# A change to a kernel

A Trainium2 kernel in raw Bass. Each change is traced through the code before it is run; then its result is given, and at the end why.

## The inputs

The reference program's inputs, by name, type and shape:

~~~text
L0_attn_x: float32 [4, 512, 128]
L0_attn_norm_w: float32 [128]
L0_attn_norm_b: float32 [128]
L0_attn_in_proj_w: float32 [772, 128]
L0_attn_conv_w: float32 [512, 4]
L0_attn_conv_b: float32 [512]
L0_attn_dt_bias: float32 [4]
L0_attn_A_log: float32 [4]
L0_attn_D: float32 [4]
L0_attn_rms_w: float32 [256]
L0_attn_out_proj_w: float32 [128, 256]
L0_ffn_gate_w: float32 [8, 128]
L0_ffn_w1: float32 [8, 128, 128]
L0_ffn_b1: float32 [8, 128]
L0_ffn_w2: float32 [8, 128, 128]
L0_ffn_b2: float32 [8, 128]
L0_ffn_w3: float32 [8, 128, 128]
L0_ffn_b3: float32 [8, 128]
L0_ffn_sw1: float32 [256, 128]
L0_ffn_sw2: float32 [256, 128]
L0_ffn_sw3: float32 [128, 256]
L0_c: float32 [4, 128]
L0_wmod: float32 [128, 768]
L1_attn_W_q: float32 [128, 128]
L1_attn_W_k: float32 [128, 128]
L1_attn_W_v: float32 [128, 128]
L1_attn_W_o: float32 [128, 128]
L1_ffn_Wr: float32 [128, 8]
L1_ffn_W1: float32 [8, 128, 512]
L1_ffn_W2: float32 [8, 512, 128]
L1_c: float32 [4, 128]
L1_wmod: float32 [128, 768]
~~~

## The kernel

This version passes the check below. Parts that the changes do not touch are left out, as marked.

~~~python
from contextlib import ExitStack
import concourse.bass as bass
from concourse import mybir
F32 = mybir.dt.float32
BF16 = mybir.dt.bfloat16
ALU = mybir.AluOpType
ACT = mybir.ActivationFunctionType
AX_X = mybir.AxisListType.X
P = 128
B, S, D = 4, 512, 128
TPB = S // P
NT = B * TPB
NTOK = B * S
# ... lines 14 to 18 left out
NH, DK = 16, 8
QG = NH // 4
# ... lines 21 to 27 left out
NEG = -1e30
# ... lines 29 to 43 left out
def offsets(fields):
    out, at = {}, 0
# ... lines 46 to 49 left out
def adaln_kernel(nc, x_in, mixw_in, moe0_in, attn_in, moe1_in, const_in, b3_in, bconst_in, kones_in, out, stop=9):
    with ExitStack() as ctx:
# ... lines 52 to 54 left out
        def sem(name):
            if name not in sems:
                sems[name] = ctx.enter_context(nc.semaphore(name))
            return sems[name]
        ps = ctx.enter_context(nc.psum_tensor("ps", [P, 8, 512], F32))
# ... lines 60 to 72 left out
        ident, identb = w["ident"], w["identb"]
        x = sb("x", [P, NT, D])
        xn = sb("xn", [P, NT, D])
        hT = sb("hT", [P, NTOK])
        siluc = sb("siluc", [P, 8])
        modT = sb("modT", [P, 6, 2, B])
        mod0 = sb("mod0", [P, B, 3 * D])
# ... lines 80 to 149 left out
        ar.at = later
        qaug = ar.take(2 * 8 * S, BF16).rearrange("p (k a t) -> p k a t", k=2, a=8)
        kaug = ar.take(2 * NH * S, BF16).rearrange("p (k a t) -> p k a t", k=2, a=NH)
        va = ar.take(2 * TPB * NH * 32).rearrange("p (k t h d) -> p k t h d", k=2, t=TPB, h=NH)
        used = Area(packed["moe0"], offsets(PACKS["moe0"])[1])
        ropet = used.take(4 * S).rearrange("p (k t) -> p k t", k=4)
        qk = used.take(2 * S).rearrange("p (k t) -> p k t", k=2)
        junk = used.take(2 * S, BF16).rearrange("p (k t) -> p k t", k=2)
        pc = ar.take(6 * S, BF16).rearrange("p (a i t) -> p a i t", a=2, i=3)
        pt = ar.take(3 * 2 * S).rearrange("p (k a t) -> p k a t", k=3, a=2)
        mx = ar.take(2 * 16).rearrange("p (k q j) -> p k q j", k=2, q=4)
        mres = ar.take(16).rearrange("p (q j) -> p q j", q=4)
        mpc = ar.take(2 * 48, BF16).rearrange("p (k q j i) -> p k q j i", k=2, q=4, j=4)
        mT = ar.take(2 * S, BF16).rearrange("p (k t) -> p k t", k=2)
        used = Area(packed["mixw"], offsets(PACKS["mixw"])[1])
        ot = used.take(S)
        rden = ar.take(16).rearrange("p (q j) -> p q j", q=4)
        at = ar.take(TPB * D).rearrange("p (q h d) -> p q h d", q=TPB, h=NH)
        aT = used.take(S)
        ao = used.take(S)
        ar.at = later
# ... lines 171 to 183 left out
        posu = sb("posu", [P, NT], mybir.dt.uint32)
        slots_x = nc.dram_tensor("slots_x", (NBLK * P, D), F32, kind="Internal").ap()
        slots_y = nc.dram_tensor("slots_y", (NBLK * P, D), F32, kind="Internal").ap()
        qkd = nc.dram_tensor("qk_parts", (B, 2, P, 3, S), BF16, kind="Internal").ap()
# ... lines 188 to 195 stand in the diff
            sp.dma_start(packed["mixw"][:, :], mixw_in).then_inc(sem("ld_mixw"), 16)
            sp.dma_start(packed["const"][:, :], const_in).then_inc(sem("ld_const"), 16)
            sp.dma_start(bconst[:, :], bconst_in).then_inc(sem("ld_bconst"), 16)
            sp.dma_start(packed["moe0"][:, :], moe0_in).then_inc(sem("ld_moe0"), 16)
            sp.dma_start(packed["attn"][:, :], attn_in).then_inc(sem("ld_attn"), 16)
            sp.wait_ge(sem("pool_const"), 3)
            sp.dma_start(slots_x.rearrange("(j p) d -> p j d", p=P), zeros[:, :].unsqueeze(1)
                         .to_broadcast([P, NBLK, D])).then_inc(sem("slots_clear"), 16)
            if stop >= 2:
                sp.wait_ge(sem("x1"), NT)
                sp.dma_start(b3f[:, :], b3_in.rearrange("p e d -> p (e d)")).then_inc(sem("ld_b3"), 16)
                sp.dma_start(packed["moe1"][:, :], moe1_in).then_inc(sem("ld_moe1"), 16)
            if stop >= 3:
# ... lines 209 to 230 stand in the diff
                    if g == 0 and b >= 2:
                        sp.wait_ge(sem("pv"), 32 * (b - 1))
# ... lines 233 to 240 stand in the diff
                sp.wait_ge(sem("stored"), 16)
                return
            sp.wait_ge(sem("scattered"), 16 * NT)
            slots = slots_x.rearrange("(j p) d -> p j d", p=P)
            for c, js in enumerate(BLOCK_GROUPS):
                sp.dma_start(xb[:, js, :], slots[:, js, :]).then_inc(sem(f"ld_blocks{c}"), 16)
            slots = slots_y.rearrange("(j p) d -> p j d", p=P)
            for c, js in enumerate(BLOCK_GROUPS):
                sp.wait_ge(sem("pr"), DENSE + js.stop)
                sp.dma_start(slots[:, js, :], ys[:, js, :]).then_inc(sem("ys_out"), 16)
            for b in range(B):
                sp.wait_ge(sem("x4"), b + 1)
                ts = slice(TPB * b, TPB * (b + 1))
                sp.dma_start(out[:, ts, :], x[:, ts, :]).then_inc(sem("stored"), 16)
            sp.wait_ge(sem("stored"), 16 * B)
        def ln_stats(v, k, src, b):
            for t in range(TPB * b, TPB * (b + 1)):
                v.bn_stats(st[:, k, t, :], src[:, t, :]).then_inc(sem("ln_stats"), 1)
# ... lines 259 to 262 left out
        def ln_rstd(pool, k, b):
# ... lines 264 to 267 left out
            pool.tensor_scalar(rs[:, k, ts], mv[:, k, ts, 1], EPS, None, ALU.add).then_inc(sem("ln_var"), 1)
            pool.wait_ge(sem("ln_var"), B * k + b + 1)
            pool.tensor_tensor(rs[:, k, ts], rs[:, k, ts], neghalf[:, ts], ALU.pow).then_inc(sem("ln_rstd"), 1)
        def ln_apply(v, k, src, dst, b):
            v.wait_ge(sem("ln_rstd"), B * k + b + 1)
            for t in range(TPB * b, TPB * (b + 1)):
                v.tensor_scalar(dst[:, t, :], src[:, t, :], mv[:, k, t, 0:1], rs[:, k, t:t + 1],
                                ALU.subtract, ALU.mult).then_inc(sem("ln_out"), 1)
        @block.gpsimd
        def _(pool):
# ... lines 278 to 288 left out
            for i in range(NT + 3):
# ... lines 290 to 298 left out
                    pool.tensor_tensor(Dx[:, k], x3, w["D"].unsqueeze(2).to_broadcast([P, HEADS, HP]),
                                       ALU.mult).then_inc(sem("Dx"), 1)
# ... lines 301 to 306 left out
                if 0 <= i - 2 < NT:
                    t = i - 2
                    pool.wait_ge(sem("ssq"), t + 1)
                    pool.tensor_scalar(rr[:, t:t + 1], ssq[:, t:t + 1], 1.0 / DI, EPS, ALU.mult,
                                       ALU.add).then_inc(sem("msq"), 1)
# ... lines 312 to 314 left out
                if 0 <= i - 3:
                    t = i - 3
                    pool.wait_ge(sem("o_gated"), t + 1)
                    pool.tensor_tensor(x[:, t, :], x[:, t, :], o[:, t % 2, :], ALU.add).then_inc(sem("x1"), 1)
# ... lines 319 to 327 left out
            def step(ins):
                m[0] += 1
                ins.then_inc(sem("b3_step"), 1)
                pool.wait_ge(sem("b3_step"), m[0])
            step(pool.memset(b3p[:, :, :], 0.0))
            step(pool.tensor_copy(b3c[:, 0], b3f[:, :]))
            step(pool.tensor_tensor(b3r[:, :], b3f[:, :], b3c[:, 0], ALU.subtract))
            step(pool.tensor_copy(b3c[:, 1], b3r[:, :]))
            step(pool.tensor_tensor(b3c[:, 2], b3r[:, :], b3c[:, 1], ALU.subtract))
            for i in range(3):
                rows = slice(32 * (i + 1), 32 * (i + 2))
                step(pool.tensor_copy(b3p[rows].rearrange("p e d -> p (e d)"), b3c[rows, i]))
            for i in range(32):
                n, e = divmod(i, E0)
# ... lines 342 to 345 left out
                else:
                    pool.wait_ge(sem("yacc"), i)
                    pool.tensor_tensor(yacc[:, ts], yacc[:, ts], pr[:, i % 2, :], ALU.add).then_inc(sem("yacc"), 1)
# ... lines 349 to 353 left out
            pool.memset(kaug[:, :, :, :], 0.0).then_inc(sem("kaug_clear"), 1)
            pool.memset(va[:, :, :, :, :], 0.0).then_inc(sem("va_clear"), 1)
            pool.wait_ge(sem("va_clear"), 1)
            pool.memset(va[:, :, :, :, DK:DK + 1], 1.0).then_inc(sem("va_clear"), 1)
# ... lines 358 to 372 stand in the diff
            if stop > 3:
                for b in range(B):
                    ln_rstd(pool, 4, b)
                pool.wait_ge(sem("posu"), 1)
# ... lines 377 to 387 left out
        def _(act):
            act.wait_ge(sem("ld_mixw"), 16)
            act.activation(siluc[:, :], w["cT"], ACT.Silu).then_inc(sem("siluc"), 1)
            for b in range(B):
                act.wait_ge(sem("ln_rstd"), b + 1)
                for t in range(TPB * b, TPB * (b + 1)):
                    act.activation(h[:, t, :], x[:, t, :], ACT.Identity, bias=nmean[:, t:t + 1])\
                        .then_inc(sem("h_centered"), 1)
                for t in range(TPB * b, TPB * (b + 1)):
                    act.wait_ge(sem("h_centered"), t + 1)
                    act.activation(h[:, t, :], h[:, t, :], ACT.Identity, scale=rs[:, 0, t:t + 1])\
                        .then_inc(sem("h_normed"), 1)
            for b in range(B):
                act.wait_ge(sem("mod0_ps"), b + 1)
                act.activation(mod0[:, b, :], ps[:, 1 + b, 0:384], ACT.Identity).then_inc(sem("mod0"), 1)
            for b in range(B):
                act.wait_ge(sem("mod1_ps"), b + 1)
                act.activation(mod1[:, b, :], ps[:, MOD1_BANK[b], :], ACT.Identity).then_inc(sem("mod0"), 1)
            for b in range(B):
                act.wait_ge(sem("xnT_ps"), b + 1)
                act.activation(hT[:, b * S:(b + 1) * S], ps[:, 6 + b % 2, :], ACT.Identity,
                               scale=w["norm_w"], bias=w["norm_b"]).then_inc(sem("hT"), 1)
            def to_tokens(b):
                for c in range(3):
                    m = 3 * b + c
                    act.wait_ge(sem("xs_ps"), m + 1)
                    src = ps[:, 6 + m % 2, :].rearrange("p (t d) -> p t d", t=TPB)
                    ts = slice(TPB * b, TPB * (b + 1))
                    dst = xs[:, ts, c * P:(c + 1) * P] if c < 2 else Bt[:, ts, :]
                    act.activation(dst, src, ACT.Identity).then_inc(sem("xs_tok"), 1)
# ... lines 418 to 450 left out
            for i in range(NT + 2):
# ... lines 452 to 460 left out
                if 0 <= i - 2:
# ... lines 462 to 465 left out
                    act.activation(yT[:, k].rearrange("p a s -> p (a s)"), ps[:, 6, k * 256:(k + 1) * 256],
                                   ACT.Identity).then_inc(sem("yT"), 1)
                    if t >= 1:
                        act.wait_ge(sem("ssq"), t)
                    act.activation(ysq[:, :], y[:, k, :], ACT.Square, accum_out=ssq[:, t:t + 1])\
# ... lines 471 to 473 left out
            def hT_evac(k, layer, scale, bias):
                for b in range(B):
                    act.wait_ge(sem("xnT_ps"), B * (k - 1) + b + 1)
                    act.activation(hT[:, b * S:(b + 1) * S], ps[:, 6 + b % 2, :], ACT.Identity,
                                   scale=modT[:, scale, layer, b:b + 1], bias=modT[:, bias, layer, b:b + 1])\
                        .then_inc(sem("hT"), 1)
# ... lines 480 to 482 left out
            for i in range(32):
                n, e = divmod(i, E0)
# ... lines 485 to 492 left out
                act.activation(s3[:, i % 2, :], ps[:, 4 + i % 2, :], ACT.Identity).then_inc(sem("s3"), 1)
# ... lines 494 to 496 left out
                    act.wait_ge(sem("sg"), j - 1)
                else:
                    act.wait_ge(sem("p2_ps"), 31 + j)
                act.activation(gT[:, j % 2, :], ps[:, 2 + j % 2, :], ACT.Silu).then_inc(sem("sh"), 1)
# ... lines 501 to 515 stand in the diff
                k = u % 2
                act.wait_ge(sem("st_ps"), u + 1)
                if u >= 3:
# ... lines 519 to 532 stand in the diff
                act.wait_ge(sem("xnT_ps"), B * 3 + b + 1)
                act.activation(hT[:, b * S:(b + 1) * S], ps[:, 6 + b % 2, :], ACT.Identity).then_inc(sem("hT"), 1)
            act.wait_ge(sem("top_diff"), 1)
            act.activation(rt[:, 10, :, 0], rt[:, 9, :, 0], ACT.Exp).then_inc(sem("top_exp"), 1)
# ... lines 537 to 542 left out
        def _(v):
# ... lines 544 to 551 left out
            def step(ins):
                n[0] += 1
                ins.then_inc(sem("mod_step"), 1)
                v.wait_ge(sem("mod_step"), n[0])
            step(v.tensor_copy(modT[:, :, :, :].rearrange("p c l b -> p (c l b)"), ps[:, 0, 0:48]))
            g = modT[:, 2:6:3].rearrange("p i l b -> p i (l b)")
            step(v.tensor_scalar(guard_tmp[:, 0], g, 0.0, -0.5, ALU.is_ge, ALU.add))
            step(v.scalar_tensor_tensor(out=guard_tmp[:, 1], in0=g, scalar=-1.0, in1=g, op0=ALU.mult, op1=ALU.max))
            step(v.scalar_tensor_tensor(out=g, in0=guard_tmp[:, 1], scalar=0.25, in1=guard_tmp[:, 0], op0=ALU.max,
                                        op1=ALU.mult))
            v.tensor_scalar(g, g, 2.0, None, ALU.mult).then_inc(sem("modT"), 1)
            v.tensor_scalar(modT[:, 1:5:3], modT[:, 1:5:3], 1.0, None, ALU.add).then_inc(sem("modT"), 1)
            for i in range(B + 3):
                if i < B:
                    b, ts = i, slice(TPB * i, TPB * (i + 1))
                    v.wait_ge(sem("h_normed"), TPB * (b + 1))
                    v.wait_ge(sem("mod0"), b + 1)
                    v.tensor_tensor(h[:, ts, :], h[:, ts, :], mod0[:, b, D:2 * D].unsqueeze(1)
                                    .to_broadcast([P, TPB, D]), ALU.mult).then_inc(sem("h_scaled"), 1)
                if 0 <= i - 1 < B:
                    b, ts = i - 1, slice(TPB * (i - 1), TPB * i)
                    v.wait_ge(sem("h_scaled"), b + 1)
                    v.tensor_tensor(h[:, ts, :], h[:, ts, :], mod0[:, b, 0:D].unsqueeze(1)
                                    .to_broadcast([P, TPB, D]), ALU.add).then_inc(sem("h"), 1)
# ... lines 576 to 583 left out
            def softplus():
# ... lines 585 to 610 left out
                for m, ins in enumerate(chain):
                    v.wait_ge(sem("dt_step"), m + 1)
                    ins().then_inc(sem("dt_step"), 1)
# ... lines 614 to 644 left out
            for i in range(NT + 3):
# ... lines 646 to 670 left out
                if 0 <= i - 1 < NT and 0 < (i - 1) % TPB < TPB - 1:
# ... lines 672 to 676 left out
                    v.tensor_tensor(prev[:, k], prev[:, k], stp, ALU.add).then_inc(sem("prev"), 1)
# ... lines 678 to 681 left out
                if 0 <= t < NT:
# ... lines 683 to 689 left out
                    v.tensor_tensor(y3, yd, Dx[:, k], ALU.add).then_inc(sem("y_a"), 1)
                    if c > 0:
                        v.tensor_tensor(Yo[:, :, :], yo, bc(eact[:, 0, t, :]), ALU.mult).then_inc(sem("y_b"), 1)
                if u >= 0:
# ... lines 694 to 697 left out
                    v.scalar_tensor_tensor(out=o[:, l, :], in0=ps[:, 7, P * (1 + l):P * (2 + l)],
                                           scalar=rr[:, u:u + 1], in1=h[:, u, :], op0=ALU.mult,
                                           op1=ALU.add).then_inc(sem("o_sum"), 1)
                if 0 <= t < NT:
                    v.wait_ge(sem("y_a"), t + 1)
                    if c > 0:
                        v.wait_ge(sem("y_b"), 2 * (3 * b + c - 1) + 1)
                        v.tensor_tensor(y3, y3, Yo[:, :, :], ALU.add).then_inc(sem("y_b"), 1)
# ... lines 706 to 725 left out
            def rstep(ins):
                nr[0] += 1
                ins.then_inc(sem("route"), 1)
# ... lines 729 to 741 left out
            v.tensor_tensor(q[0], logits, bc8(one[2]), ALU.subtract).then_inc(sem("gate_shifted"), 1)
# ... lines 743 to 771 left out
            def product(i):
# ... lines 773 to 777 left out
                v.scalar_tensor_tensor(out=pr[:, i % 2, :], in0=ps[:, 6 + i % 2, :], scalar=w["b2"][:, e:e + 1],
                                       in1=s3[:, i % 2, :], op0=ALU.add, op1=ALU.mult).then_inc(sem("pr"), 1)
# ... lines 780 to 793 left out
            for n in range(B):
# ... lines 795 to 797 left out
                v.tensor_tensor(yacc[:, ts], yacc[:, ts], ps[:, Z_BANK[n], :], ALU.add).then_inc(sem("y0_sum"), 1)
# ... lines 799 to 801 left out
            for n in range(B):
                tt = slice(TPB * n, TPB * (n + 1))
                v.wait_ge(sem("y0T_ps"), n + 1)
                v.tensor_tensor(x[:, tt, :], x[:, tt, :], ps[:, 4 + n % 2, :].rearrange("p (t d) -> p t d", t=TPB),
                                ALU.add).then_inc(sem("x2"), 1)
            if stop == 2:
                return
            for b in range(B):
                v.wait_ge(sem("x2"), b + 1)
                ln_stats(v, 3, x, b)
# ... lines 812 to 912 stand in the diff
                return
            for b in range(B):
                v.wait_ge(sem("x3"), b + 1)
                ln_stats(v, 4, x, b)
                ln_moments(v, 4, b)
            for b in range(B):
                ln_apply(v, 4, x, xn, b)
                ts = slice(TPB * b, TPB * (b + 1))
                for i, op in ((2, ALU.mult), (1, ALU.add)):
# ... lines 922 to 935 left out
            rstep(v.tensor_tensor_scan(flat[1], w["segment"], flat[0], 0.0, ALU.mult, ALU.add))
            rstep(v.tensor_tensor(d[2], d[1][:, :, NT - 1:NT].to_broadcast([P, E1, NT]),
                                  w["full"].unsqueeze(1).to_broadcast([P, E1, NT]), ALU.is_gt))
            rstep(v.tensor_reduce(nblk[:, 0, :].unsqueeze(2), d[2], AX_X, ALU.add))
            rstep(v.tensor_tensor_scan(nblk[:, 1, :], ones[:, 0:E1], nblk[:, 0, :], 0.0, ALU.mult, ALU.add))
            rstep(v.tensor_tensor(nblk[:, 2, :], nblk[:, 1, :], nblk[:, 0, :], ALU.subtract))
            rstep(v.tensor_tensor(d[3], d[1], d[0], ALU.subtract))
            rstep(v.scalar_tensor_tensor(out=d[4], in0=nblk[:, 2, :].unsqueeze(2).to_broadcast([P, E1, NT]),
                                         scalar=float(P), in1=d[3], op0=ALU.mult, op1=ALU.add))
            rstep(v.tensor_tensor(d[4], d[4], rank, ALU.add))
            rstep(v.tensor_tensor(d[5], d[4], q[5].rearrange("p t e -> p e t"), ALU.mult))
            rstep(v.tensor_reduce(pos, d[5].rearrange("p e t -> p t e"), AX_X, ALU.add))
            v.tensor_scalar(posu[:, :], pos[:, :, 0], -1.0, None, ALU.add).then_inc(sem("posu"), 1)
# ... lines 949 to 955 left out
            v.tensor_tensor(rt[:, 9, :, 0], rt[:, 8, :, 0], rt[:, 2, :, 0], ALU.subtract).then_inc(sem("top_diff"), 1)
# ... lines 957 to 977 left out
            for b in range(B):
# ... lines 979 to 985 left out
                v.tensor_tensor(x[:, ts, :], x[:, ts, :], yt[:, ts, :], ALU.add).then_inc(sem("x4"), 1)
        @block.tensor
        def _(pe):
# ... lines 989 to 1002 left out
            for b in range(B):
                if b == 3:
                    pe.wait_ge(sem("mod0"), 1)
                for n, c in enumerate((2, 3, 4, 5)):
                    mm = pe.matmul(ps[:, MOD1_BANK[b], n * D:(n + 1) * D], modT[:, c, 1, b:b + 1].to_broadcast([P, P]),
                                   ident, start=True, stop=True)
                mm.then_inc(sem("mod1_ps"), 1)
            def transposes(k, b):
                pe.wait_ge(sem("ln_out"), NT * (k - 1) + TPB * (b + 1))
                if b >= 2:
                    pe.wait_ge(sem("hT"), B * (k - 1) + b - 1)
# ... lines 1014 to 1016 left out
            pe.wait_ge(sem("mod0"), 2 * B)
# ... lines 1018 to 1031 left out
            for b in range(B):
                pe.wait_ge(sem("hT"), b + 1)
# ... lines 1034 to 1046 left out
                if b == 0:
                    pe.wait_ge(sem("hT"), B)
# ... lines 1049 to 1126 left out
            def logits(k, weights, name):
                for b in range(B):
                    pe.wait_ge(sem("hT"), B * (k - 1) + b + 1)
# ... lines 1130 to 1187 left out
            def shared_out(j):
                n, i = divmod(j, 2)
# ... lines 1190 to 1194 left out
            for j in range(8):
                n, i = divmod(j, 2)
# ... lines 1197 to 1200 left out
                pe.matmul(ps[:, 2 + j % 2, :], w["sw1"][:, i * P:(i + 1) * P], hT[:, ts], start=True,
                          stop=True).then_inc(sem("sa_ps"), 1)
                pe.matmul(ps[:, 4 + j % 2, :], w["sw2"][:, i * P:(i + 1) * P], hT[:, ts], start=True,
# ... lines 1204 to 1207 left out
            for n in range(B):
# ... lines 1209 to 1211 left out
                for i in range(TPB):
                    mm = pe.transpose(ps[:, 4 + n % 2, i * P:(i + 1) * P], yacc[:, n * S + i * P:n * S + (i + 1) * P],
                                      ident)
                mm.then_inc(sem("y0T_ps"), 1)
            if stop == 2:
                return
            pe.wait_ge(sem("ld_attn"), 16)
            pe.wait_ge(sem("y0"), B)
            for b in range(B):
# ... lines 1221 to 1240 stand in the diff
                                   stop=True)
# ... lines 1242 to 1258 stand in the diff
                mm.then_inc(sem("ring_ps"), 1)
            def scores_T(u):
                s, i = divmod(u, 8)
                b, g = divmod(s, QG)
                kt, jp = 3 - i // 2, i % 2
                n = S - kt * P
                if i == 0:
                    pe.wait_ge(sem(f"m_rows{s % 2}"), 32 * (s // 2 + 1))
                if u >= 2:
                    pe.wait_ge(sem("probs"), u - 1)
                for hh in range(2):
                    bank = 4 + 2 * (u % 2) + hh
                    pe.matmul(ps[:, bank, 0:P], identb, w["causal"], start=True, stop=True)
                    mm = pe.matmul(ps[:, bank, 0:n], kaug[0:KM, b % 2, 4 * g + 2 * jp + hh, kt * P:(kt + 1) * P],
# ... lines 1273 to 1279 stand in the diff
                n = S - kt * P
                if i == 0 and s >= 1:
                    pe.wait_ge(sem("ot"), s)
                pe.wait_ge(sem("probs"), u + 1)
                pe.wait_ge(sem("va"), b + 1)
                for hh in range(2):
                    j = 2 * jp + hh
                    mm = pe.matmul(ps[32 * j:32 * j + 32, 3, kt * P:S], va[:, b % 2, kt, 4 * g + j, :],
                                   pt[:, u % 3, hh, 0:n], start=(kt == 3), stop=True, skip_group_check=True)
# ... lines 1289 to 1329 stand in the diff
            pe.wait_ge(sem("probs"), 128)
            pe.wait_ge(sem("ld_moe1"), 16)
            for b in range(B):
                pe.wait_ge(sem("h4"), b + 1)
# ... lines 1334 to 1341 left out
            for i in range(-1, NBLK + 2):
                if 0 <= i + 1 < NBLK:
                    j = i + 1
                    for c, js in enumerate(BLOCK_GROUPS):
# ... lines 1346 to 1349 left out
                    pe.transpose(ps[:, 2 + j % 2, 0:P], xb[:, j, :], ident).then_inc(sem("xT_ps"), 1)
# ... lines 1351 to 1358 left out
                if 0 <= i - 1 < NBLK:
# ... lines 1360 to 1363 left out
                    for q in range(4):
                        mm = pe.transpose(ps[:, 4 + j % 2, q * P:(q + 1) * P], gs[:, j % 2, q * P:(q + 1) * P], ident)
# ... lines 1366 to 1377 left out
def shape_constants():
# ... lines 1379 to 1384 left out
    cos = np.cos(ang)[:, d // 2].T
    sin = np.sin(ang)[:, d // 2].T * np.where(d % 2 == 0, -1.0, 1.0)[:, None]
    mask = np.zeros((P, 4 * P), np.float32)
# ... lines 1388 to 1412 left out
def lay_out(i):
    import numpy as np
    a = {k: np.asarray(v) for k, v in i.items()}
    def rows(v):
# ... lines 1417 to 1470 left out
~~~

## The check

Each version is built for the chip and then run in the instruction-level simulator with its race detector on. The run must end, and the outputs must be finite and agree with the reference within bounds. A version can fail by a data race, a semaphore race, a deadlock, NaN or inf, wrong values, a read of memory that it has not written, or a refusal by the build. The simulator fills memory that was never written with NaN and refuses most reads of bytes that still belong to an earlier tile. The race detector takes semaphore waits and drains, with what follows from them, as order. Queue order serves between TensorE's matmuls and transposes, except in the row-tile case below; on another engine it does not order a compute instruction's write after an earlier compute instruction's read, whatever the distance. It also counts as data races, when nothing orders them, two engines on one PSUM bank and 32-partition quadrant, reads included; two matmuls from different row tiles of one tiling mode into one bank and quadrant; and two Pool instructions in which different Q7 cores both read or both write the same 16 partitions, the cores being counted from each operand's start partition. A wait on an engine's compute instruction covers its earlier compute instructions. Most reads of SBUF or PSUM bytes last written under another tensor's name are refused, padding included.

## Change 1, to the kernel above

~~~diff
--- before.py
+++ after.py
@@ -188,8 +188,36 @@
         block = ctx.enter_context(nc.Block())
         FINAL = {1: NT, 2: B, 3: B, 9: B}
         BLOCK_GROUPS = [slice(j, min(j + 6, NBLK)) for j in range(0, NBLK, 6)]
-        def modrow(i):
-            return mod0[:, :, i * D:(i + 1) * D]
+        RING = 3
+        ring = []
+        def first_pass_unit(i):
+            return 3 - i // 4, i % 4
+        def ring_projection(b, j):
+            ring.append(((("rope", b, j), ("rope", 4 * b + j + 1)) if j < 4 else (("va", b), ("va", b + 1))))
+        for b in (0, 1):
+            for j in range(5):
+                ring_projection(b, j)
+        for it in range(-2, 17):
+            for i in range(8):
+                if it + 2 < 16:
+                    for n in (2 * i, 2 * i + 1):
+                        ring.append((("mx", it + 2, n), ("mx", 16 * (it + 2) + n + 1)))
+                if i == 2 and 0 <= it + 1 < 16:
+                    ring.append((("mT", it + 1), ("mT", it + 2)))
+                if i == 3 and 0 <= it - 1:
+                    ring.append((("oT", it - 1), ("at", it)))
+                if i == 5 and it >= 4 and it % 4 == 0:
+                    ring.append((("aT", it // 4 - 1), ("aT", it // 4)))
+                if i == 7 and it >= 4 and it % 4 == 0:
+                    ring.append((("ao", it // 4 - 1), ("ao", it // 4)))
+                if it in (2, 6) and i % 2 == 0:
+                    ring_projection((it + 6) // 4, i // 2)
+                if it in (4, 8) and i == 6:
+                    ring_projection((it + 4) // 4, 4)
+        ring_at = {item: n for n, (item, _) in enumerate(ring)}
+        def ring_read(engine, *item):
+            engine.wait_ge(sem("ring_ps"), ring_at[item] + 1)
+            return ring_at[item] % RING
         @block.sync
         def _(sp):
             sp.dma_start(x[:, :, :], x_in).then_inc(sem("ld_x"), 16)
@@ -209,22 +237,24 @@
                 sp.wait_ge(sem("kaug_clear"), 1)
                 for k in range(2):
                     sp.dma_start(kaug[KR:KM, k, :, :], kones_in).then_inc(sem("k_ones"), 16)
-                def relayout(b):
-                    sp.wait_ge(sem("parts"), 2 * (b + 1))
-                    for a in range(2):
-                        sp.dma_start(qkd[b, a], pc[:, a]).then_inc(sem("parts_out"), 16)
-                    sp.wait_ge(sem("parts_out"), 32 * (b + 1))
-                    if b >= 2:
+                def parts_out(b, a):
+                    sp.wait_ge(sem("parts"), 2 * b + a + 1)
+                    sp.dma_start(qkd[b, a], pc[:, a]).then_inc(sem("parts_out"), 16)
+                def relayout(b, a):
+                    sp.wait_ge(sem("parts_out"), 16 * (2 * b + a + 1))
+                    if b >= 2 and a == 0:
                         sp.wait_ge(sem("pv"), 8 * 4 * (b - 1))
                     for hh in range(2):
                         for c in range(PIECES):
                             rows = slice((hh * PIECES + c) * DK, (hh * PIECES + c + 1) * DK)
-                            for a, (dst, part) in enumerate(((qaug[rows, b % 2, :, :], (0, 0, 0, 1, 1, 2)[c]),
-                                                             (kaug[rows, b % 2, hh::2, :], (0, 1, 2, 0, 1, 0)[c]))):
-                                src = qkd[b, a, :, part, :].rearrange("(r h d) t -> h d r t", h=2, d=DK)[hh]
-                                sp.dma_start(dst, src).then_inc(sem(f"aug{b % 2}"), 16)
-                relayout(0)
-                relayout(1)
+                            part = ((0, 0, 0, 1, 1, 2), (0, 1, 2, 0, 1, 0))[a][c]
+                            dst = kaug[rows, b % 2, hh::2, :] if a else qaug[rows, b % 2, :, :]
+                            src = qkd[b, a, :, part, :].rearrange("(r h d) t -> h d r t", h=2, d=DK)[hh]
+                            sp.dma_start(dst, src).then_inc(sem(f"aug{b % 2}"), 16)
+                for b in range(2):
+                    for a in range(2):
+                        parts_out(b, a)
+                        relayout(b, a)
                 for s in range(NT):
                     sp.wait_ge(sem("mT"), s + 1)
                     b, g = divmod(s, QG)
@@ -233,8 +263,11 @@
                     for i in range(2):
                         sp.dma_start(qaug[KR:KM, b % 2, 2 * g + i, :], mT[6 * i:6 * i + 6, s % 2, :])\
                             .then_inc(sem(f"m_rows{s % 2}"), 16)
-                    if s in (5, 9):
-                        relayout((s - 1) // 4 + 1)
+                    if s in (4, 8):
+                        parts_out(s // 4 + 1, 0)
+                        parts_out(s // 4 + 1, 1)
+                        relayout(s // 4 + 1, 0)
+                        relayout(s // 4 + 1, 1)
             if stop < 9:
                 sp.wait_ge(sem("x_final"), FINAL[stop])
                 sp.dma_start(out, x[:, :, :]).then_inc(sem("stored"), 16)
@@ -358,15 +391,19 @@
             for b in range(B):
                 ln_rstd(pool, 3, b)
             for b in range(B):
-                for a in range(2):
-                    i = 2 * b + a
+                for i in (2 * b, 2 * b + 1):
+                    a = i % 2
                     pool.wait_ge(sem("rope"), 2 * (i + 1))
                     if i >= 2:
                         pool.wait_ge(sem("parts"), i - 1)
                     pool.tensor_tensor(qk[:, a, :], ropet[:, 2 * a, :], ropet[:, 2 * a + 1, :], ALU.add)\
                         .then_inc(sem("qk"), 1)
+                for i in (2 * b, 2 * b + 1):
+                    a = i % 2
                     pool.wait_ge(sem("part_hi"), i + 1)
                     pool.tensor_tensor(qk[:, a, :], qk[:, a, :], pc[:, a, 0, :], ALU.subtract).then_inc(sem("res"), 1)
+                for i in (2 * b, 2 * b + 1):
+                    a = i % 2
                     pool.wait_ge(sem("part_mid"), i + 1)
                     pool.tensor_tensor(pc[:, a, 2, :], qk[:, a, :], pc[:, a, 1, :], ALU.subtract)\
                         .then_inc(sem("parts"), 1)
@@ -501,15 +538,14 @@
             if stop == 2:
                 return
             hT_evac(3, 1, 1, 0)
-            def parts(b):
-                for a in range(2):
-                    i = 2 * b + a
-                    act.wait_ge(sem("qk"), i + 1)
-                    if b >= 1:
-                        act.wait_ge(sem("parts_out"), 32 * b)
-                    act.activation(pc[:, a, 0, :], qk[:, a, :], ACT.Identity).then_inc(sem("part_hi"), 1)
-                    act.wait_ge(sem("res"), i + 1)
-                    act.activation(pc[:, a, 1, :], qk[:, a, :], ACT.Identity).then_inc(sem("part_mid"), 1)
+            def part_hi(b, a):
+                act.wait_ge(sem("qk"), 2 * b + a + 1)
+                if b >= 1:
+                    act.wait_ge(sem("parts_out"), 16 * (2 * b - 1 + a))
+                act.activation(pc[:, a, 0, :], qk[:, a, :], ACT.Identity).then_inc(sem("part_hi"), 1)
+            def part_mid(b, a):
+                act.wait_ge(sem("res"), 2 * b + a + 1)
+                act.activation(pc[:, a, 1, :], qk[:, a, :], ACT.Identity).then_inc(sem("part_mid"), 1)
             def probs(u):
                 kt = 3 - (u % 8) // 2
                 n = S - kt * P
@@ -519,14 +555,35 @@
                     act.wait_ge(sem("pv"), u - 2)
                 act.activation(pt[:, u % 3, :, 0:n], ps[:, 4 + 2 * k:6 + 2 * k, 0:n], ACT.Exp,
                                scale=ATT_SCALE).then_inc(sem("probs"), 1)
-            parts(0)
-            parts(1)
-            for it in range(-2, 16):
-                if it in (4, 8):
-                    parts(it // 4 + 1)
-                if it >= 0:
-                    for i in range(8):
+            for b in range(2):
+                for a in range(2):
+                    part_hi(b, a)
+                for a in range(2):
+                    part_mid(b, a)
+            for it in range(-2, 17):
+                for i in range(8):
+                    if 0 <= it < 16:
                         probs(8 * it + i)
+                    if i == 0 and it >= 1:
+                        s = it - 1
+                        act.wait_ge(sem("pv"), 8 * (s + 1))
+                        if s >= 1:
+                            act.wait_ge(sem("at"), s)
+                        act.activation(ot[:, :], ps[:, 3, :], ACT.Identity).then_inc(sem("ot"), 1)
+                    if i == 2 and 0 <= it + 1 < 16:
+                        s = it + 1
+                        k = ring_read(act, "mT", s)
+                        if s >= 2:
+                            act.wait_ge(sem(f"m_rows{s % 2}"), 32 * (s // 2))
+                        act.activation(mT[0:12, s % 2, :], ps[0:12, k, 0:256].bitcast(BF16), ACT.Identity)\
+                            .then_inc(sem("mT"), 1)
+                    if i == 5 and it >= 4 and it % 4 == 0:
+                        k = ring_read(act, "aT", it // 4 - 1)
+                        act.activation(aT[:, :], ps[:, k, :], ACT.Identity).then_inc(sem("aT"), 1)
+                    if it in (3, 7) and i in (1, 2):
+                        part_hi((it + 5) // 4, i - 1)
+                    if it in (3, 7) and i in (4, 5):
+                        part_mid((it + 5) // 4, i - 4)
             if stop == 3:
                 return
             for b in range(B):
@@ -812,101 +869,89 @@
                 ln_moments(v, 3, b)
             for b in range(B):
                 ln_apply(v, 3, x, xn, b)
-            ring = [0]
-            def ring_wait():
-                ring[0] += 1
-                v.wait_ge(sem("ring_ps"), ring[0])
-                return (ring[0] - 1) % 2
-            def projections(b):
-                for a in range(2):
-                    for half, table in enumerate(("cos", "sin")):
-                        k = ring_wait()
-                        if b >= 1:
-                            v.wait_ge(sem("qk"), 2 * (b - 1) + a + 1)
-                        v.tensor_tensor(ropet[:, 2 * a + half, :], ps[:, k, :], w[table], ALU.mult)\
-                            .then_inc(sem("rope"), 1)
-                k = ring_wait()
+            def rope(b, j):
+                k = ring_read(v, "rope", b, j)
+                if b >= 1:
+                    v.wait_ge(sem("qk"), 2 * (b - 1) + j // 2 + 1)
+                v.tensor_tensor(ropet[:, j, :], ps[:, k, :], w[("cos", "sin")[j % 2]], ALU.mult)\
+                    .then_inc(sem("rope"), 1)
+            def values(b):
+                k = ring_read(v, "va", b)
                 v.wait_ge(sem("va_clear"), 2)
                 if b >= 2:
                     v.wait_ge(sem("pv"), 32 * (b - 1))
                 v.tensor_copy(va[:, b % 2, :, :, 0:DK], ps[:, k, :].rearrange("p (t h d) -> p t h d", t=TPB, h=NH))\
                     .then_inc(sem("va"), 1)
-            def maxima(s):
-                def unit(i):
-                    qt, j = divmod(i, 4)
-                    n = P * (qt + 1)
-                    k = ring_wait()
-                    if i == 0 and s >= 2:
-                        v.wait_ge(sem("m_parts"), 4 * (s - 1))
-                    if 16 * s + i >= 2:
-                        v.wait_ge(sem("mx"), 16 * s + i - 1)
-                    v.tensor_tensor_reduce(out=junk[:, i % 2, 0:n], in0=ps[:, k, 0:n], in1=w["mask"][:, (3 - qt) * P:4 * P],
-                                           scale=1.0, scalar=3 * NEG, op0=ALU.add, op1=ALU.max,
-                                           accum_out=mx[:, s % 2, qt, j:j + 1]).then_inc(sem("mx"), 1)
-                return unit
-            def max_parts(s):
+            def maximum(s, i):
+                qt, j = first_pass_unit(i)
+                n = P * (qt + 1)
+                k = ring_read(v, "mx", s, i)
+                if i == 0 and s >= 2:
+                    v.wait_ge(sem("m_parts"), 4 * (s - 1))
+                if 16 * s + i >= 2:
+                    v.wait_ge(sem("mx"), 16 * s + i - 1)
+                v.tensor_tensor_reduce(out=junk[:, i % 2, 0:n], in0=ps[:, k, 0:n], in1=w["mask"][:, (3 - qt) * P:4 * P],
+                                       scale=1.0, scalar=3 * NEG, op0=ALU.add, op1=ALU.max,
+                                       accum_out=mx[:, s % 2, qt, j:j + 1]).then_inc(sem("mx"), 1)
+            def max_parts(s, step):
                 k = s % 2
-                v.wait_ge(sem("mx"), 16 * (s + 1))
-                v.tensor_scalar(mpc[:, k, :, :, 0], mx[:, k], -1.0, None, ALU.mult).then_inc(sem("m_parts"), 1)
-                v.wait_ge(sem("m_parts"), 4 * s + 1)
-                v.scalar_tensor_tensor(out=mres[:, :, :], in0=mx[:, k], scalar=-1.0, in1=mpc[:, k, :, :, 0],
-                                       op0=ALU.mult, op1=ALU.subtract).then_inc(sem("m_parts"), 1)
-                v.wait_ge(sem("m_parts"), 4 * s + 2)
-                v.tensor_copy(mpc[:, k, :, :, 1], mres[:, :, :]).then_inc(sem("m_parts"), 1)
-                v.wait_ge(sem("m_parts"), 4 * s + 3)
-                v.tensor_tensor(mpc[:, k, :, :, 2], mres[:, :, :], mpc[:, k, :, :, 1], ALU.subtract)\
-                    .then_inc(sem("m_parts"), 1)
-            def mT_evac(s):
-                k = ring_wait()
-                if s >= 2:
-                    v.wait_ge(sem(f"m_rows{s % 2}"), 32 * (s // 2))
-                v.tensor_copy(mT[0:12, s % 2, :], ps[0:12, k, 0:256].bitcast(BF16)).then_inc(sem("mT"), 1)
-            def o_evac(s):
-                v.wait_ge(sem("pv"), 8 * (s + 1))
-                if s >= 1:
-                    v.wait_ge(sem("oT_ps"), s)
-                v.tensor_copy(ot[:, :], ps[:, 3, :]).then_inc(sem("ot"), 1)
+                if step == 0:
+                    v.wait_ge(sem("mx"), 16 * (s + 1))
+                else:
+                    v.wait_ge(sem("m_parts"), 4 * s + step)
+                if step == 0:
+                    ins = v.tensor_scalar(mpc[:, k, :, :, 0], mx[:, k], -1.0, None, ALU.mult)
+                elif step == 1:
+                    ins = v.scalar_tensor_tensor(out=mres[:, :, :], in0=mx[:, k], scalar=-1.0, in1=mpc[:, k, :, :, 0],
+                                                 op0=ALU.mult, op1=ALU.subtract)
+                elif step == 2:
+                    ins = v.tensor_copy(mpc[:, k, :, :, 1], mres[:, :, :])
+                else:
+                    ins = v.tensor_tensor(mpc[:, k, :, :, 2], mres[:, :, :], mpc[:, k, :, :, 1], ALU.subtract)
+                ins.then_inc(sem("m_parts"), 1)
             def o_norm(s):
                 b, g = divmod(s, QG)
-                o4 = ps[:, 2, :].rearrange("p (q j d) -> p q j d", q=4, j=4)
-                v.wait_ge(sem("oT_ps"), s + 1)
+                k = ring_read(v, "oT", s)
+                o4 = ps[:, k, :].rearrange("p (q j d) -> p q j d", q=4, j=4)
                 if s >= 1:
                     v.wait_ge(sem("at"), s)
                 v.reciprocal(rden[:, :, :], o4[:, :, :, DK]).then_inc(sem("rden"), 1)
                 v.wait_ge(sem("rden"), s + 1)
                 if g == 0 and b >= 1:
-                    v.wait_ge(sem("aT_ps"), b)
+                    v.wait_ge(sem("aT"), b)
                 v.tensor_tensor(at[:, :, 4 * g:4 * g + 4, :], o4[:, :, :, 0:DK],
                                 rden[:, :, :].unsqueeze(3).to_broadcast([P, 4, 4, DK]), ALU.mult).then_inc(sem("at"), 1)
             def attn_out(b):
-                v.wait_ge(sem("aT_ps"), b + 1)
-                v.tensor_copy(aT[:, :], ps[:, 2, :]).then_inc(sem("aT"), 1)
-                v.wait_ge(sem("ao_ps"), b + 1)
+                k = ring_read(v, "ao", b)
                 tt = slice(TPB * b, TPB * (b + 1))
                 v.tensor_tensor(ao[:, :].rearrange("p (t d) -> p t d", t=TPB),
-                                ps[:, 2, :].rearrange("p (t d) -> p t d", t=TPB),
+                                ps[:, k, :].rearrange("p (t d) -> p t d", t=TPB),
                                 mod1[:, b, 0:D].unsqueeze(1).to_broadcast([P, TPB, D]), ALU.mult).then_inc(sem("ao"), 1)
                 v.wait_ge(sem("ao"), b + 1)
                 v.tensor_tensor(x[:, tt, :], x[:, tt, :], ao[:, :].rearrange("p (t d) -> p t d", t=TPB), ALU.add)\
                     .then_inc(sem("x3"), 1)
-            projections(0)
-            projections(1)
-            for it in range(-2, 16):
-                if it in (4, 8):
-                    projections(it // 4 + 1)
-                if 0 <= it + 1 < 16:
-                    mT_evac(it + 1)
-                if it + 2 < 16:
-                    unit = maxima(it + 2)
-                    for i in range(8):
-                        unit(2 * i)
-                        unit(2 * i + 1)
-                    max_parts(it + 2)
-                if it >= 0:
-                    o_evac(it)
-                    o_norm(it)
-                    if it % QG == QG - 1:
-                        attn_out(it // QG)
+            for b in range(2):
+                for j in range(4):
+                    rope(b, j)
+                values(b)
+            for it in range(-2, 17):
+                for i in range(8):
+                    if it + 2 < 16:
+                        maximum(it + 2, 2 * i)
+                    if i < 2 and 0 <= it + 1 < 16:
+                        max_parts(it + 1, 2 * i)
+                    if it + 2 < 16:
+                        maximum(it + 2, 2 * i + 1)
+                    if i < 2 and 0 <= it + 1 < 16:
+                        max_parts(it + 1, 2 * i + 1)
+                    if i == 3 and 0 <= it - 1:
+                        o_norm(it - 1)
+                    if i == 7 and it >= 4 and it % 4 == 0:
+                        attn_out(it // 4 - 1)
+                    if it in (2, 6) and i % 2 == 0:
+                        rope((it + 6) // 4, i // 2)
+                    if it in (4, 8) and i == 6:
+                        values((it + 4) // 4)
             if stop == 3:
                 v.wait_ge(sem("x3"), B)
                 v.nop().then_inc(sem("x_final"), B)
@@ -1221,20 +1266,18 @@
                 transposes(3, b)
             pe.wait_ge(sem("hT"), B * 3)
             pe.wait_ge(sem("x2"), B)
-            ring = [0]
-            read = []
-            def ring_bank(name, count):
-                if len(read) >= 2:
-                    pe.wait_ge(sem(read[-2][0]), read[-2][1])
-                read.append((name, count))
-                return (len(read) - 1) % 2
-            def projections(b):
-                for a, n in enumerate("qk"):
-                    for half in range(2):
-                        k = ring_bank("rope", 4 * b + 2 * a + half + 1)
-                        pe.matmul(ps[:, k, :], w[f"w{n}" + "s" * half], hT[:, b * S:(b + 1) * S], start=True,
-                                  stop=True).then_inc(sem("ring_ps"), 1)
-                k = ring_bank("va", b + 1)
+            def ring_bank(*item):
+                n = ring_at[item]
+                if n >= RING:
+                    reader, count = ring[n - RING][1]
+                    pe.wait_ge(sem(reader), count)
+                return n % RING
+            def project(b, j):
+                k = ring_bank("rope", b, j)
+                pe.matmul(ps[:, k, :], w[("wq", "wqs", "wk", "wks")[j]], hT[:, b * S:(b + 1) * S], start=True,
+                          stop=True).then_inc(sem("ring_ps"), 1)
+            def project_values(b):
+                k = ring_bank("va", b)
                 for i in range(TPB):
                     t = TPB * b + i
                     mm = pe.matmul(ps[:, k, i * P:(i + 1) * P], hT[:, t * P:(t + 1) * P], w["wv"], start=True,
@@ -1242,17 +1285,17 @@
                 mm.then_inc(sem("ring_ps"), 1)
             def scores(s, i):
                 b, g = divmod(s, QG)
-                qt, j = divmod(i, 4)
+                qt, j = first_pass_unit(i)
                 n = P * (qt + 1)
                 if g == 0 and i == 0:
                     pe.wait_ge(sem(f"aug{b % 2}"), 16 * 24 * (b // 2 + 1))
                     pe.wait_ge(sem("k_ones"), 32)
-                k = ring_bank("mx", 16 * s + i + 1)
+                k = ring_bank("mx", s, i)
                 pe.matmul(ps[:, k, 0:n], qaug[0:KR, b % 2, 2 * g + j // 2, qt * P:(qt + 1) * P],
                           kaug[0:KR, b % 2, 4 * g + j, 0:n], start=True, stop=True).then_inc(sem("ring_ps"), 1)
             def maxima_T(s):
                 pe.wait_ge(sem("m_parts"), 4 * (s + 1))
-                k = ring_bank("mT", s + 1)
+                k = ring_bank("mT", s)
                 for qt in range(4):
                     mm = pe.transpose(ps[0:12, k, 64 * qt:64 * (qt + 1)].bitcast(BF16),
                                       mpc[:, s % 2, qt].rearrange("p j i -> p (j i)"), identb)
@@ -1273,7 +1316,7 @@
                                    qaug[0:KM, b % 2, 2 * g + jp, kt * P:S], start=False, stop=True,
                                    skip_group_check=True)
                 mm.then_inc(sem("st_ps"), 1)
-            def values(u):
+            def weighted_values(u):
                 s, i = divmod(u, 8)
                 b, g = divmod(s, QG)
                 kt, jp = 3 - i // 2, i % 2
@@ -1289,41 +1332,48 @@
                 mm.then_inc(sem("pv"), 1)
             def o_T(s):
                 pe.wait_ge(sem("ot"), s + 1)
-                if s >= 1:
-                    pe.wait_ge(sem("at"), s)
+                k = ring_bank("oT", s)
                 for qt in range(4):
-                    mm = pe.transpose(ps[:, 2, qt * P:(qt + 1) * P], ot[:, qt * P:(qt + 1) * P], ident)
-                mm.then_inc(sem("oT_ps"), 1)
+                    mm = pe.transpose(ps[:, k, qt * P:(qt + 1) * P], ot[:, qt * P:(qt + 1) * P], ident)
+                mm.then_inc(sem("ring_ps"), 1)
+            def a_T(b):
+                pe.wait_ge(sem("at"), 4 * (b + 1))
+                k = ring_bank("aT", b)
+                for qt in range(4):
+                    mm = pe.transpose(ps[:, k, qt * P:(qt + 1) * P], at[:, qt].rearrange("p h d -> p (h d)"), ident)
+                mm.then_inc(sem("ring_ps"), 1)
             def attn_out(b):
-                pe.wait_ge(sem("at"), 4 * (b + 1))
+                pe.wait_ge(sem("aT"), b + 1)
+                k = ring_bank("ao", b)
                 for qt in range(4):
-                    mm = pe.transpose(ps[:, 2, qt * P:(qt + 1) * P], at[:, qt].rearrange("p h d -> p (h d)"), ident)
-                mm.then_inc(sem("aT_ps"), 1)
-                pe.wait_ge(sem("aT"), b + 1)
-                for qt in range(4):
-                    mm = pe.matmul(ps[:, 2, qt * P:(qt + 1) * P], aT[:, qt * P:(qt + 1) * P], w["wo"], start=True,
+                    mm = pe.matmul(ps[:, k, qt * P:(qt + 1) * P], aT[:, qt * P:(qt + 1) * P], w["wo"], start=True,
                                    stop=True)
-                mm.then_inc(sem("ao_ps"), 1)
-            projections(0)
-            projections(1)
-            for it in range(-2, 16):
-                if it in (4, 8):
-                    projections(it // 4 + 1)
-                if 0 <= it + 1 < 16:
-                    maxima_T(it + 1)
+                mm.then_inc(sem("ring_ps"), 1)
+            for b in range(2):
+                for j in range(4):
+                    project(b, j)
+                project_values(b)
+            for it in range(-2, 17):
                 for i in range(8):
                     if it + 2 < 16:
                         scores(it + 2, 2 * i)
                         scores(it + 2, 2 * i + 1)
-                    if it >= 0:
+                    if 0 <= it < 16:
                         scores_T(8 * it + i)
-                        if i >= 1:
-                            values(8 * it + i - 1)
-                if it >= 0:
-                    values(8 * it + 7)
-                    o_T(it)
-                    if it % QG == QG - 1:
-                        attn_out(it // QG)
+                    if 0 <= 8 * it + i - 1 < 128:
+                        weighted_values(8 * it + i - 1)
+                    if i == 2 and 0 <= it + 1 < 16:
+                        maxima_T(it + 1)
+                    if i == 3 and 0 <= it - 1:
+                        o_T(it - 1)
+                    if i == 5 and it >= 4 and it % 4 == 0:
+                        a_T(it // 4 - 1)
+                    if i == 7 and it >= 4 and it % 4 == 0:
+                        attn_out(it // 4 - 1)
+                    if it in (2, 6) and i % 2 == 0:
+                        project((it + 6) // 4, i // 2)
+                    if it in (4, 8) and i == 6:
+                        project_values((it + 4) // 4)
             if stop == 3:
                 return
             pe.wait_ge(sem("ao"), B)
~~~

### Trace

**Step 1. Inventory.**
- Hunk 1 removes `modrow` and adds `RING = 3`, the list `ring`, `ring_at` and `ring_read`. It touches banks 0 to 2 and `ring_ps`.
- Hunk 2 splits SP's relayout into `parts_out(b, a)` and `relayout(b, a)`. It touches `pc`, `qkd`, `qaug`, `kaug`, `parts_out`, `aug0` and `aug1`.
- Hunk 3 moves the late relayouts from s = 5, 9 to s = 4, 8.
- Hunk 4 reorders Pool into three passes over a pair (`qk`, `res`, `parts`).
- Hunks 5 and 6 split ACT's `parts` into `part_hi` and `part_mid`, and give ACT the evacuations `ot`, `mT` and `aT`.
- Hunk 7 gives DVE the functions `rope`, `values`, `maximum`, stepped `max_parts`, `o_norm` and `attn_out`, with it up to 16.
- Hunks 8 to 11 change PE: `ring_bank(*item)`, `project`, `project_values`, `a_T`, `attn_out` and the new loop.

**Step 2. Does PE's emission order equal the list order?** The list opens with b = 0, 1 and j = 0..4. PE issues four `project` calls and one `project_values` for each, so items 0 to 9 match. At it = -2, i = 0 both have mx(0,0), mx(0,1). At it = 4 they agree again: i=2 gives mx4, mx5, mT(5); i=3 gives mx6, mx7, oT(3); i=5 gives mx10, mx11, aT(0); i=6 gives mx12, mx13, va(2); i=7 gives mx14, mx15, ao(0). At it = 16 only oT(15), aT(3) and ao(3) remain. The release counts also agree: oT(s) is released by `at` = s+1, aT(b) by `aT` = b+1, and rope(b,j) by 4b+j+1. The orders match.

**Step 3. Bank 2 is now used from item 2. Who used it before?** Shared-expert Silu reads on ACT and DVE sums used these banks. PE executes `pe.wait_ge(sem("hT"), B * 3)` and `pe.wait_ge(sem("x2"), B)` first. Those cover the earlier ACT and DVE instructions. After the loop, the wait in `o_T(15)` for `ot` 16 covers ACT's last read of bank 3, and `ao` ≥ 4 covers the last ring read.

**Step 4. Can ACT, PE and DVE wait in a circle?** At it = 4, i = 0:
- ACT runs probs(32), then waits pv ≥ 32.
- PE runs scores_T(32), then weighted_values(31), which needs probs ≥ 32. That is met.
- ACT's `ot` also needs `at` ≥ 3, which is o_norm(2) at (3,3).
- weighted_values(32) at (4,1) waits `ot` ≥ 4, which ACT has given.

At (4,2), maxima_T(5) waits m_parts 24. DVE finishes those steps at (4,1), and PE has already fed mx0 to mx3. No cycle shows.

**Step 5. Are reused buffers on the moved reads safe?**
- `mT` slot s%2: the wait on `m_rows` ≥ 32·(s//2) covers the DMA reads of s-2.
- `ot`: `at` ≥ s follows o_T(s-1).
- `aT`: `ring_read(act, "aT", b)` lies beyond ao(b-1), so PE has finished reading it.
- `at`: the wait `aT` ≥ b follows a_T(b-1).
- `mx` slot: maximum(s,0) waits m_parts ≥ 4(s-1), which is all of max_parts(s-2).
- `mres` and `mpc`: steps 1 to 3 each wait for the previous one; for the `mpc` slot, the `ring_ps` waits of maximum(s, ·) lie beyond mT(s-2), so PE has finished reading it.
- The bf16 read of PSUM by ACT is legal, since a read may have any dtype, and the output goes to SBUF.

**Step 6. Pool and ACT in the opening pairs.** Pool issues qk 1, 2, then res 1, 2, then parts 1, 2. ACT issues hi 0, hi 1, mid 0, mid 1 to match. part_hi(1,0) waits parts_out ≥ 16 and part_hi(1,1) waits ≥ 32. SP issues DMA (0,0), and relayout(0,0) waits 16 before (0,1) goes out; it then waits 32, 48 and 64 in turn. Only one `parts_out` DMA is in flight at any time here, so each threshold names one DMA.

**Step 7. Late relayouts: is that still so?** At s = 4 SP runs
`parts_out(s // 4 + 1, 0)`, `parts_out(s // 4 + 1, 1)`, `relayout(s // 4 + 1, 0)`.
The semaphore stands at 64. DMA (2,0) goes out after parts ≥ 5 and DMA (2,1) after parts ≥ 6, each with `.then_inc(sem("parts_out"), 16)`. Only then does relayout(2,0) wait 16·(2·2+0+1) = 80.

Does anything make DMA (2,0) complete before (2,1) starts? The sole wait between them is parts ≥ 6, from Pool's `pc[:, 1, 2, :]` write. That follows part_mid(2,1), res 6 and qk 6. part_hi(2,1) waits 16·(4-1+1) = 64, which is the b = 1 DMAs. None of these depends on DMA (2,0).

The DMA page of the Trainium skill says DMAs on the same queue are not ordered in completion. It adds that, with two in flight on one semaphore, a threshold for the first can be met by the second's increments. So 80 can be reached by (2,1) alone or by a mixture. relayout(2,0) would then read `qkd[2, 0]` while it is still being written.

**Step 8. Does the pv wait rescue it?** In relayout(2,0), `sp.wait_ge(sem("pv"), 8 * 4 * (b - 1))` waits for 32. That concerns PE's b = 0 work and depends on neither DMA, so it may delay SP but gives no order. relayout(2,1) waits 96, the full total, which is sound. The wait for 80 is not.

**Step 9. A second place.** ACT's part_hi(3,0) waits 16·(6-1+0) = 80 on the same semaphore, meaning DMA (2,0) has finished reading `pc[:, 0]`. ACT reaches it at it = 7. It requires qk ≥ 7, whose producers do not depend on the late DMAs. SP, after relayout(2,1) waited 96, goes on to m_rows for s = 5. That fact reaches ACT through scores_T(40) and st_ps well before it = 7, so this wait is ordered after both increments. The ambiguous ones are SP's 80 for b = 2, and 112 for b = 3 at s = 8, where (3,0) and (3,1) again leave together from 96.

**Step 10. Remaining places.** The `aug` count is 2·2·6 = 24 DMAs per b, matching `16 * 24 * (b // 2 + 1)`. Slot 0 of `qaug` and `kaug` is overwritten after pv ≥ 32, past all b = 0 scores. values(2) at (4,6) waits pv ≥ 32, given at (4,0). For `ao`, the mx waits in between cover the earlier read on DVE.

**Step 11. Weighing.** The ring, the moved evacuations and the stepped maxima close. The one fault is the intermediate threshold 80 on `parts_out` with two unordered DMAs incrementing it. It is structural on every schedule, and the first thing wrong is the wait itself, which different increments can meet. The DRAM read of `qkd[2, 0]` is its consequence and would be the data-race form of the same fault. The forecast is a semaphore race at the s = 4 relayout.

Verdict before the run: it fails with a semaphore race (chance of passing: 9 in 100).

### Result

The version failed with a semaphore race.

~~~text
SemaphoreRace: SP (I-146) waits for semaphore $114 parts_out >= 80, which can be met by SP (I-142) (incremented it to 80) and also by SP (I-144) (incremented it to 96): on hardware the wait may pass after either.
~~~

## Trying a fix

Step 7 found this fault. SP's I-146 is the wait for 80 in `relayout(2, 0)`; I-142 and I-144 are DMAs (2,0) and (2,1), unordered. The repair must order (2,1) after that wait. Swapping two lines mends s = 8 and its 112 too, using the opening's order.

~~~diff
--- before.py
+++ after.py
@@ -266,6 +266,6 @@
                     if s in (4, 8):
                         parts_out(s // 4 + 1, 0)
+                        relayout(s // 4 + 1, 0)
                         parts_out(s // 4 + 1, 1)
-                        relayout(s // 4 + 1, 0)
                         relayout(s // 4 + 1, 1)
             if stop < 9:
~~~

DMA (b,1) now leaves only after SP has waited for (b,0), so 80 and 112 each name one DMA; the wait for 80 in `part_hi(3, 0)` is covered too. The counts stay. The pv waits for 32 and 64 now also precede the second DMA, but PE reaches those counts without batch b's parts, so no circle appears. A second fault hidden by the first remains the main risk. Chance of passing: 85 in 100.

The patched version passed the check.

The patch cures the fault: the passing run shows no race left, though it was not run on a chip. It gives up the overlap of the two late stores, and the second now also follows the pv wait. "The repair must order (2,1) after that wait" is too strong: one wait for the full 32·(b+1) before both relayouts would also serve. No other printed place needs mending.

## Why change 1 failed

A count below the total of the DMAs in flight on one semaphore names none of them, as the Trainium skill's DMA page has it. Before the change SP waited for the full 32·(b+1) of each pair, and ACT for 32·b. A chip could pass the early wait and read a stale `qkd[2, 0]`; that harm was not run.

The trace in hindsight. The forecast was right, and Step 7 decided it. Step 9 is false where it says of qk ≥ 7 "whose producers do not depend on the late DMAs". rope(3,0) runs at it = 6, after `scores(8, 0)` in PE's order, which waits for aug0 ≥ 16·24·2 = 768 and so for the relayouts of b = 2. Its conclusion that ACT's wait for 80 is ordered still holds. The failing run settles SP's wait for 80. The wait at s = 8 has the same form but is not named by the message; the patched version orders both. Step 3 rests partly on left-out readers of bank 2, and the passing result leaves no simulator fault there.

To carry over. When a change waits for one of several DMAs that share a semaphore, check that each later one is issued after that wait, or after the DMAs that the wait counts are known to have completed. Otherwise wait for the full count of those in flight.
